# A change to a kernel

A Trainium2 kernel in raw Bass. Each change is traced through the code before it is run; then its result is given, and at the end why.

## The inputs

From the reference program:

~~~python
kernel_name = 'mk_flamingo_gated_d2_seqx_r4_d26c5f'
~~~

The reference program's inputs, by name, type and shape:

~~~text
x: float32 [1, 2048, 256]
ctx_1024: float32 [1, 1601, 256]
mask_BxS2_bk0: bool [1, 1601]
g_xattn: float32 [2]
g_ffn: float32 [2]
L0_xattn_g1: float32 [256]
L0_xattn_b1: float32 [256]
L0_xattn_g2: float32 [256]
L0_xattn_b2: float32 [256]
L0_xattn_Wq: float32 [256, 1024]
L0_xattn_Wkv: float32 [256, 2048]
L0_xattn_Wout: float32 [1024, 256]
L0_ffn_router_w: float32 [256, 8]
L0_ffn_router_b: float32 [8]
L0_ffn_W1: float32 [8, 256, 128]
L0_ffn_b1: float32 [8, 128]
L0_ffn_W2: float32 [8, 128, 256]
L0_ffn_b2: float32 [8, 256]
L1_xattn_Wq: float32 [256, 256]
L1_xattn_bq: float32 [256]
L1_xattn_Wk: float32 [256, 256]
L1_xattn_bk: float32 [256]
L1_xattn_Wv: float32 [256, 256]
L1_xattn_bv: float32 [256]
L1_xattn_Wo: float32 [256, 256]
L1_xattn_bo: float32 [256]
L1_ffn_w_gate: float32 [1024, 256]
L1_ffn_w_up: float32 [1024, 256]
L1_ffn_w_down: float32 [256, 1024]
~~~

## The kernel

This version passes the check below. Parts that the changes do not touch are left out, as marked.

~~~python
import concourse.bass as bass
from concourse import mybir
from contextlib import ExitStack
FP32 = mybir.dt.float32
FP16 = mybir.dt.float16
BF16 = mybir.dt.bfloat16
ALU = mybir.AluOpType
ACT = mybir.ActivationFunctionType
AX = mybir.AxisListType
P = 128
D = 256
DC = D // P
TOK = 2048
NX = TOK // P
CTX = 1601
NCT = -(-CTX // P)
CTXP = NCT * P
CTX_LAST = CTX - (NCT - 1) * P
QB = 512
NU = TOK // QB
HALF = P // 2
EPS = 1e-5
WSCALE = 16.0
# ... lines 24 to 28 left out
def wait(eng, sem, value):
    if not isinstance(value, int) or value > 0:
        eng.wait_ge(sem, value)
def split_even(n, parts):
    return [(j + 1) * n // parts - j * n // parts for j in range(parts)]
class Semaphores:
    def __init__(self, nc, tag):
        self.nc, self.tag, self.all = nc, tag, []
    def __call__(self, name):
        self.all.append(self.nc.alloc_semaphore(f"{self.tag}_{name}"))
# ... lines 39 to 47 left out
def allocate(nc, ctx):
    m = Memory()
    def sb(name, shape, dt=FP32):
        return ctx.enter_context(nc.sbuf_tensor(name, shape, dt))
# ... lines 52 to 56 left out
    m.ident = sb("ident", [P, P])
    m.tg = sb("tanh_gates", [P, 4])
    m.slot = [ctx.enter_context(nc.psum_tensor(f"slot{n}", [P, 1024], FP32)) for n in range(2)]
    m.bank = [ctx.enter_context(nc.psum_tensor(f"bank{n}", [P, 512], FP32)) for n in range(2)]
    m.wide = ctx.enter_context(nc.psum_tensor("wide", [P, 1024], FP32))
    return m
def stage_setup(nc, m, x_in, gates_in):
    with Semaphores(nc, "setup") as sem, ExitStack() as ctx:
# ... lines 65 to 70 left out
        def _(sp):
# ... lines 72 to 75 left out
        def _(pool):
# ... lines 77 to 81 left out
        def _(act):
            act.wait_ge(gates_sem, 16)
            nc.scalar.activation(m.tg[:, :], gates[:, :], ACT.Tanh)
def stage_norm(nc, m, tag, src, nt, hi=None, lo=None, norms=1, affine=None, load=None, rows=None):
    groups = [list(range(a, min(a + 4, nt))) for a in range(0, nt, 4)] if rows is None else []
    with Semaphores(nc, tag) as sem, ExitStack() as ctx:
        def sb(name, shape, dt=FP32):
            return ctx.enter_context(nc.sbuf_tensor(f"{tag}_{name}", shape, dt))
# ... lines 90 to 100 left out
        turned, y_ready, hi_done, lo_done = sem("turned"), sem("y_ready"), sem("hi_done"), sem("lo_done")
# ... lines 102 to 106 left out
        def _(sp):
# ... lines 108 to 115 left out
        def _(dve):
# ... lines 117 to 144 left out
        def _(act):
# ... lines 146 to 151 left out
            for g, tiles in enumerate(groups):
                w = len(tiles) * P
                for c in range(DC):
# ... lines 155 to 160 left out
                    else:
                        nc.scalar.activation(y[:, n % 2, 0:w], m.slot[n % 2][:, 0:w], ACT.Identity,
                                             bias=gb[:, 1, c:c + 1], scale=gb[:, 0, c:c + 1]).then_inc(y_ready, 1)
                    act.wait_ge(y_ready, n + 1)
                    nc.scalar.activation(hi[:, c, g * 512:g * 512 + w], y[:, n % 2, 0:w], ACT.Copy).then_inc(hi_done, 1)
        @block.tensor
        def _(pe):
            for g, tiles in enumerate(groups):
                pe.wait_ge(normed, (norms - 1) * nt + tiles[-1] + 1)
                for c in range(DC):
# ... lines 171 to 173 left out
                    for j, t in enumerate(tiles):
                        last = nc.tensor.transpose(m.slot[n % 2][:, j * P:(j + 1) * P], xn[:, t, c * P:(c + 1) * P],
                                                   m.ident[:, :])
                    last.then_inc(turned, 1)
class Attention:
    def __init__(self, name, latents, head, heads, q_scale, biased, gate):
        self.name = name
        self.latents = latents
        self.head = head
        self.heads = heads
        self.pitch = P // heads
        self.groups = 16 // heads
        self.stacked = head < HALF
        self.q_scale = q_scale
        self.biased = biased
        self.gate = gate
        self.ring = 8 if self.stacked else 5
        self.nl = NX if latents else 0
        self.nt = self.nl + NCT
# ... lines 193 to 195 left out
        self.vgroups = [list(range(a, min(a + 4, self.nt))) for a in range(0, self.nt, 4)]
        self.qblock = P // heads
        self.nblock = QB // self.qblock
        self.mchunks = [(a, 512, False) for a in range(0, self.nl * P, 512)]
        self.mchunks += [(a, CTXP // 4, True) for a in range(0, CTXP, CTXP // 4)]
# ... lines 201 to 209 stand in the diff
    NKQ = NK + NU
    MS = a.msteps
    G, PITCH, QW, NB, RP = a.heads, a.pitch, a.qblock, a.nblock, a.ring
    PAIRS = G // 2
    NS = NT * PAIRS
    STEPS, TILES = NU * NS, NU * NT
    n_pass = 1 if a.stacked else 2
    with Semaphores(nc, a.name) as sem, ExitStack() as ctx:
        def sb(name, shape, dt=FP32):
            return ctx.enter_context(nc.sbuf_tensor(f"{a.name}_{name}", shape, dt))
        nb = 2 if a.biased else 0
        w_st = sb("w_staged", [P, 3 * DC * P + nb])
# ... lines 222 to 227 left out
        wo = sb("wo", [P, D])
        y = sb("y", [P, RY, 512])
        kn_hi, kn_lo = sb("kn_hi", [P, KEYS], FP16), sb("kn_lo", [P, KEYS], FP16)
        qn_hi, qn_lo = sb("qn_hi", [P, TOK], FP16), sb("qn_lo", [P, TOK], FP16)
        kmask = sb("k_masked", [P, CTXP], FP16)
# ... lines 233 to 240 stand in the diff
        prob = sb("prob", [P, RP, 2 * QB])
        if not a.stacked:
# ... lines 243 to 252 stand in the diff
        mbias = sb("mask_bias", [P, NT])
        if a.biased:
            qk_bias, bscale = sb("qk_bias", [P, 2]), sb("bias_scale", [P, 2])
            bv = sb("bv", [P, a.groups, P])
            bo = sb("bo", [P, D])
            bos = sb("bo_gated", [P, D])
        w_loaded, w_split, wo_loaded = sem("w_loaded"), sem("w_split"), sem("wo_loaded")
        split16, wscale_set = sem("w_scaled"), sem("wscale_set")
        mask_loaded, bias_loaded = sem("mask_loaded"), sem("bias_loaded")
        zeros_set, prep = sem("zeros_set"), sem("prep")
        proj_done, proj_read = sem("proj_done"), sem("proj_read")
        y_used, y_hi = sem("y_used"), sem("y_hi")
        next_ready, kmask_part = sem("next_ready"), sem("kmask_part")
        k_laid = [sem(f"k_laid{c}") for c in range(len(a.kparts))]
        q_laid = [sem(f"q_laid{u}") for u in range(NU)]
        scores_ready, probs_ready, av_done = sem("scores_ready"), sem("probs_ready"), sem("av_done")
# ... lines 269 to 301 stand in the diff
            return groups_before(it) if a.biased else it * NKQ
        @block.sync
        def _(sp):
            sp.dma_start(w_st[:, :], w_in[0, :, :]).then_inc(w_loaded, 16)
            sp.dma_start(valid_u8[:, :], mask_in[0][0:1, :].broadcast_to([P, CTXP])).then_inc(mask_loaded, 16)
            sp.dma_start(mcol_u8[:, :], mask_in[1]).then_inc(mask_loaded, 16)
            if a.biased:
                sp.dma_start(bv[:, :, :].rearrange("p n c -> p (n c)"), bv_in[0:1, :].broadcast_to([P, a.groups * P])).then_inc(bias_loaded, 16)
# ... lines 310 to 329 stand in the diff
                c = slice(lo * P, hi * P)
                for h in range(G):
                    r = slice(h * PITCH, h * PITCH + a.head)
                    if a.stacked:
                        parts = [(k_op[h][0][0:a.head, c], kn_hi[r, c]),
                                 (k_op[h][0][a.head:2 * a.head, c], kn_hi[r, c]),
                                 (k_op[h][0][2 * a.head:3 * a.head, c], kn_lo[r, c])]
                    else:
                        parts = [(k_op[h][0][0:HALF, c], kn_hi[r, c]), (k_op[h][0][HALF:P, c], kn_hi[r, c]),
                                 (k_op[h][1][0:HALF, c], kn_lo[r, c])]
                    for dst, src in parts:
# ... lines 341 to 364 stand in the diff
            pair(0, first=True)
            with sp.Fori(0, a.groups - 1) as i:
                pair(i)
            pair(a.groups - 1, last=True)
        @block.gpsimd
        def _(pool):
            def split(n):
                scale = wscale[:, 0:1].broadcast_to([P, 3 * DC * P])
                pool.wait_ge(w_loaded, n * 16 + 16)
                nc.gpsimd.tensor_tensor(w_hi[:, :], w_st[:, 0:3 * DC * P], scale, ALU.mult)
                if a.biased:
                    nc.gpsimd.tensor_tensor(qk_bias[:, :], w_st[:, 3 * DC * P:], bscale[:, :], ALU.mult)
# ... lines 377 to 398 stand in the diff
                nc.gpsimd.memset(bscale[:, 0:1], a.q_scale)
            nc.gpsimd.memset(w16[:, 0:1], 0.0).then_inc(wscale_set, 1)
            pool.wait_ge(wscale_set, 1)
            split(0)
            pool.wait_ge(proj_read, NKQ)
# ... lines 404 to 411 stand in the diff
                g0, y0 = groups_before(it), y_before(it)
                n = 0
                if kq:
                    for j in range(NKQ):
                        w = a.kchunks[j][1] if j < NK else QB
                        act.wait_ge(proj_done, g0 + n + 1)
                        wait(act, y_used, y0 + n - RY + 1)
                        src = bank_of(n)[:, 0:w]
                        scale = (1.0 if j < NK else a.q_scale) / WSCALE
                        if a.biased:
                            b = qk_bias[:, 1:2] if j < NK else qk_bias[:, 0:1]
                            nc.scalar.activation(y[:, n % RY, 0:w], src, ACT.Identity, bias=b, scale=scale).then_inc(proj_read, 1)
                        else:
                            nc.scalar.activation(y[:, n % RY, 0:w], src, ACT.Copy, scale=scale).then_inc(proj_read, 1)
                        n += 1
                if values:
                    for tiles in a.vgroups:
                        w = len(tiles) * P
                        act.wait_ge(proj_done, g0 + n + 1)
                        src = bank_of(n)[:, 0:w]
                        if a.biased:
                            wait(act, y_used, y0 + n - RY + 1)
                            nc.scalar.activation(y[:, n % RY, 0:w], src, ACT.Copy, scale=1.0 / WSCALE).then_inc(proj_read, 1)
                        else:
# ... lines 436 to 450 stand in the diff
                        slot = slots.index(("scores", u, t))
                        nc.scalar.activation(prob[:, k % RP, :], m.slot[slot % 2][:, :], ACT.Exp,
                                             bias=mbias[:, t // PAIRS:t // PAIRS + 1]).then_inc(probs_ready, 1)
            act.wait_ge(prep, 1)
            project(0, True, False)
# ... lines 456 to 461 stand in the diff
            link_sem = sem("dve_chain")
            def link(ins):
                chain[0] += 1
                ins.then_inc(link_sem, 1)
# ... lines 466 to 474 stand in the diff
            for h in range(G):
                for op, v in ((k_op, 1.0), (q_op, 0.0)):
# ... lines 477 to 485 stand in the diff
            if a.biased:
                dve.wait_ge(bias_loaded, 32)
                ones_cols = bv[:, :, :].rearrange("p n (h c) -> p (n h) c", c=PITCH)[:, :, PITCH // 2:]
                link(nc.vector.memset(ones_cols, 1.0))
                link(nc.vector.tensor_scalar(bos[:, :], bo[:, :], m.tg[:, a.gate:a.gate + 1], None, ALU.mult))
# ... lines 491 to 508 stand in the diff
                        nc.vector.tensor_copy(hi[:, c0:c0 + w], y[:, n % RY, 0:w]).then_inc(y_hi, 1)
                        dve.wait_ge(y_hi, it * NKQ + j + 1)
                        nc.vector.tensor_tensor(lo[:, c0:c0 + w], y[:, n % RY, 0:w], hi[:, c0:c0 + w], ALU.subtract).then_inc(y_used, 1)
                        if key and not a.kchunks[j][2]:
                            b0 = c0 - NL * P
                            km = kmask[:, b0:b0 + w]
                            nc.vector.scalar_tensor_tensor(km, hi[:, c0:c0 + w], k0[:, 0:1], valid[:, b0:b0 + w],
                                                           ALU.subtract, ALU.mult).then_inc(kmask_part, 1)
                            dve.wait_ge(kmask_part, it * (NK - NL // 4) + (j - NL // 4) + 1)
# ... lines 518 to 526 left out
                if values and a.biased:
                    for tiles in a.vgroups:
                        w = len(tiles)
                        dve.wait_ge(proj_read, g0 + n + 1)
                        row = bv[:, pair_v:pair_v + 1, :] if isinstance(pair_v, int) else bv[:, bass.ds(pair_v, 1), :]
                        nc.vector.tensor_tensor(val[:, tiles[0]:tiles[-1] + 1, :],
                                                y[:, n % RY, 0:w * P].rearrange("p (t c) -> p t c", c=P),
                                                row.broadcast_to([P, w, P]), ALU.add).then_inc(y_used, 1)
                        n += 1
            def max_step(it, u, s):
                c, j = s // NB, s % NB
                w = a.mchunks[c][1]
                if s == 0:
                    wait(dve, neg_ready, it * NU + u)
                dve.wait_ge(max_ready, it * NU * MS + u * MS + s + 1)
                nc.vector.reduce_max(part_max[:, j:j + 1, c], wide[s % 2][:, 0:w], AX.X).then_inc(max_used, 1)
            def max_of_unit(it, u):
                dve.wait_ge(max_used, it * NU * MS + (u + 1) * MS)
# ... lines 545 to 562 stand in the diff
                else:
# ... lines 564 to 629 stand in the diff
                g0 = groups_before(it)
                n = 0
                pe.wait_ge(w_split, it + 1)
                if kq:
                    for j in range(NKQ):
                        key = j < NK
# ... lines 636 to 638 left out
                        wait(pe, proj_read, g0 + n - 3 if n >= 4 else 0)
# ... lines 640 to 645 left out
                        ins.then_inc(proj_done, 1)
                        n += 1
                if values:
                    for tiles in a.vgroups:
                        wait(pe, proj_read, g0 + n - 3 if n >= 4 else 0)
# ... lines 651 to 657 left out
                        ins.then_inc(proj_done, 1)
                        n += 1
                return n
            max_before = [None, None]
            def max_step(it, u, s):
                c, j = s // NB, s % NB
                first, w, masked = a.mchunks[c]
                if u == 0 and s == 0:
                    pe.wait_ge(next_ready, it + 1)
                wait(pe, *wide_free(it, s % 2))
                src = (kmask if masked else kn_hi)[:, first:first + w]
                nc.tensor.matmul(wide[s % 2][:, 0:w], qdiag[:, u * NB + j, :, :].rearrange("p h q -> p (h q)"), src,
                                 start=True, stop=True).then_inc(max_ready, 1)
                max_before[s % 2] = (max_used, u * MS + s + 1)
# ... lines 672 to 694 stand in the diff
                free_slot(i, k, groups)
                for z in range(2):
                    h = first_head + z
# ... lines 698 to 708 stand in the diff
                pe.wait_ge(probs_ready, i * STEPS + k + PAIRS)
                for h in range(G):
                    r = slice(h * PITCH, (h + 1) * PITCH)
# ... lines 712 to 782 stand in the diff
    with Semaphores(nc, "moe") as sem, ExitStack() as ctx:
        def sb(name, shape, dt=FP32):
            return ctx.enter_context(nc.sbuf_tensor(f"moe_{name}", shape, dt))
        rw, rw_h, rw_l = sb("rw", [P, DC, NE]), sb("rw_hi", [P, DC, NE], FP16), sb("rw_lo", [P, DC, NE], FP16)
        w1, w1_h, w1_l = sb("w1", [P, DC, NE, EF]), sb("w1_hi", [P, DC, NE, EF], FP16), sb("w1_lo", [P, DC, NE, EF], FP16)
# ... lines 788 to 807 left out
        step_used, out_used = sem("step_used"), sem("out_used")
# ... lines 809 to 816 left out
        def _(sp):
# ... lines 818 to 826 left out
        def _(pool):
# ... lines 828 to 831 left out
        def _(act):
# ... lines 833 to 853 left out
        def _(dve):
            chain = [0]
            def link(ins):
                chain[0] += 1
                ins.then_inc(dvec, 1)
                dve.wait_ge(dvec, chain[0])
# ... lines 860 to 892 left out
            def residual(b):
                dve.wait_ge(step_used, (b + 1) * NE)
                for z in range(2):
                    xs = m.x[:, 4 * b + 2 * z:4 * b + 2 * z + 2, :].rearrange("p t d -> p (t d)")
                    ins = nc.vector.scalar_tensor_tensor(xs, obank(b, z), tgs[:, 0:1], xs, ALU.mult, ALU.add)
                ins.then_inc(out_used, 1)
# ... lines 899 to 909 left out
        def _(pe):
# ... lines 911 to 919 left out
            def first(n):
# ... lines 921 to 932 left out
            def spread(n):
# ... lines 934 to 973 left out
def stage_quantised(nc, m, xn, gate, wg_in, wu_in, wd_in):
    KF = FF // P
    with Semaphores(nc, "ffn") as sem, ExitStack() as ctx:
        def sb(name, shape, dt=FP32):
            return ctx.enter_context(nc.sbuf_tensor(f"ffn_{name}", shape, dt))
        wf = [sb(f"w{n}", [P, 2048]) for n in range(3)]
        wq = [sb(f"wq{n}", [P, 2048], BF16) for n in range(3)]
        ones = sb("ones", [P, P])
# ... lines 982 to 990 left out
        w_loaded, dvec, wsum_done, wmean_done, wq_done = sem("w_loaded"), sem("dve_chain"), sem("wsum_done"), sem("wmean_done"), sem("wq_done")
# ... lines 992 to 997 left out
        def _(sp):
# ... lines 999 to 1002 left out
        def _(dve):
            chain = [0]
            def link(ins):
                chain[0] += 1
                ins.then_inc(dvec, 1)
                dve.wait_ge(dvec, chain[0])
# ... lines 1009 to 1035 left out
            def residual(t):
                dve.wait_ge(down_ready, t + 1)
                nc.vector.scalar_tensor_tensor(m.x[:, t, :], m.bank[1][:, 0:D], hdq[:, t % 2:t % 2 + 1], m.x[:, t, :], ALU.mult, ALU.add).then_inc(x_done, 1)
# ... lines 1039 to 1067 left out
        def _(act):
# ... lines 1069 to 1078 left out
        def _(pe):
# ... lines 1080 to 1123 left out
def stage_context(nc, m, ctxt_in):
    with Semaphores(nc, "context") as sem, ExitStack() as ctx:
# ... lines 1126 to 1131 left out
        def _(sp):
            sp.dma_start(c32[:, :, 0:CTX], ctxt_in.rearrange("(c p) t -> p c t", p=P)).then_inc(loaded, 16)
        @block.gpsimd
        def _(pool):
            nc.gpsimd.memset(c32[:, :, CTX:CTXP], 0.0).then_inc(padded, 1)
        @block.vector
        def _(dve):
# ... lines 1139 to 1145 left out
def stage_store(nc, m, out):
    with Semaphores(nc, "store") as sem, ExitStack() as ctx:
# ... lines 1148 to 1150 left out
        def _(sp):
            sp.dma_start(out.rearrange("(t p) d -> p t d", p=P), m.x[:, :, :]).then_inc(stored, 16)
            sp.wait_ge(stored, 16)
def flamingo_kernel(nc, t, out, stages=4):
    with ExitStack() as ctx:
        m = allocate(nc, ctx)
        stage_setup(nc, m, t["x"], t["gates"])
        if stages >= 1:
            with nc.sbuf_tensor("ctx_rows", [P, NCT, D], FP32) as rows:
# ... lines 1160 to 1170 left out
        if stages >= 4:
            with nc.sbuf_tensor("xn_rows", [P, NX, D], FP32) as rows:
# ... lines 1173 to 1233 left out
~~~

## The check

Each version is built for the chip and then run in the instruction-level simulator with its race detector on. The run must end, and the outputs must be finite and agree with the reference within bounds. A version can fail by a data race, a semaphore race, a deadlock, NaN or inf, wrong values, a read of memory that it has not written, or a refusal by the build. The simulator fills memory that was never written with NaN and refuses most reads of bytes that still belong to an earlier tile. The race detector takes semaphore waits and drains, with what follows from them, as order. Queue order serves between TensorE's matmuls and transposes, except in the row-tile case below; on another engine it does not order a compute instruction's write after an earlier compute instruction's read, whatever the distance. It also counts as data races, when nothing orders them, two engines on one PSUM bank and 32-partition quadrant, reads included; two matmuls from different row tiles of one tiling mode into one bank and quadrant; and two Pool instructions in which different Q7 cores both read or both write the same 16 partitions, the cores being counted from each operand's start partition. A wait on an engine's compute instruction covers its earlier compute instructions. Most reads of SBUF or PSUM bytes last written under another tensor's name are refused, padding included.

## Change 1, to the kernel above

~~~diff
--- before.py
+++ after.py
@@ -201,9 +201,13 @@
         self.msteps = len(self.mchunks) * self.nblock
         n = 4 if latents else 2
         self.kparts = [(j * self.nt // n, (j + 1) * self.nt // n) for j in range(n)]
-        self.pool_tiles = [t for t in range(self.nt) if t * 17 // 29 != (t + 1) * 17 // 29] if not self.stacked else []
+        self.pool_tiles = [t for t in range(self.nt) if t * 20 // 29 != (t + 1) * 20 // 29] if not self.stacked else []
         self.dve_tiles = [t for t in range(self.nt) if t not in self.pool_tiles] if not self.stacked else []
-        self.raw_after, self.den_after, self.turn_after, self.out_after = (2, 5, 8, 12) if self.stacked else (0, 2, 4, 6)
+        if self.stacked:
+            self.raw_at, self.den_after, self.att_at, self.out_after = 3, 4, 10, 14
+        else:
+            self.raw_at, self.den_after, self.att_at, self.out_after = 2, 4, 10, 13
+        self.turn_after, self.res_at = 7, self.out_after + 2
 def stage_attention(nc, m, a, w_in, wo_in, mask_in, bv_in=None, bo_in=None):
     NT, NL, KEYS = a.nt, a.nl, a.keys
     NK, NV = len(a.kchunks), len(a.vgroups)
@@ -233,8 +237,7 @@
         qdiag = sb("q_diag", [P, TOK // QW, G, QW], FP16)
         part_max = sb("part_max", [P, NB, len(a.mchunks)])
         neg_max = sb("neg_max", [P, NB])
-        shift = sb("shift", [NB, G, QB], FP16)
-        diag = sb("diag", [NB, NB, QW])
+        shift = sb("shift", [NB, P], FP16)
         k_op = [[sb(f"k_op{h}{n}", [P, KEYS], FP16) for n in range(n_pass)] for h in range(G)]
         q_op = [[sb(f"q_op{h}{n}", [P, TOK], FP16) for n in range(n_pass)] for h in range(G)]
         val = sb("val", [P, NT, P])
@@ -243,10 +246,10 @@
             acc_v, acc_p = sb("acc_v", [P, 2, 2 * QB]), sb("acc_p", [P, 2, 2 * QB])
             ones = sb("ones", [P, HALF])
         else:
-            raw = sb("raw", [P, QB])
             spread = sb("spread", [P, P])
         rden = sb("rden", [P, QB])
         att = sb("att", [P, QB])
+        gated = sb("gated", [P, 2 * QB])
         valid_u8 = sb("valid_u8", [P, CTXP], mybir.dt.uint8)
         valid = sb("valid", [P, CTXP], FP16)
         mcol_u8 = sb("mcol_u8", [P, NCT], mybir.dt.uint8)
@@ -269,33 +272,38 @@
         added_v, added_p = sem("added_v"), sem("added_p")
         raw_ready = sem("raw_ready")
         den_ready, den_used = sem("den_ready"), sem("den_used")
-        att_ready, out_ready, out_used = sem("att_ready"), sem("out_ready"), sem("out_used")
+        att_ready, out_ready = sem("att_ready"), sem("out_ready")
+        gated_ready, res_added = sem("gated_ready"), sem("res_added")
         max_ready, max_used = sem("max_ready"), sem("max_used")
-        neg_ready, neg_turned, shift_ready = sem("neg_ready"), sem("neg_turned"), sem("shift_ready")
+        neg_ready, neg_turned = sem("neg_ready"), sem("neg_turned")
+        shift_ready, shift_laid = sem("shift_ready"), sem("shift_laid")
         block = ctx.enter_context(nc.Block())
         def summed(tiles, i, u, n):
-            return (i * NU + u) * (len(tiles) - 1) + n
+            return (i * NU + u) * (len(tiles) - 1) + n + 1
+        def place(i, u):
+            return i * NU + u + 1
         wide = [m.wide[:, n * 512:(n + 1) * 512] for n in range(2)]
         slots = []
         for u in range(NU):
             for t in range(NS):
                 slots.append(("scores", u, t))
-                if u and t == a.den_after:
-                    slots.append(("den", u - 1, 0))
-                if u and t == a.out_after:
-                    slots.append(("out", u - 1, 0))
-        slots.append(("den", NU - 1, 0))
-        slots.append(("out", NU - 1, 0))
-        places = split_even(MS, NS)
+                if t == a.den_after:
+                    slots.append(("den", u, 0))
+                if t == a.out_after:
+                    slots.append(("out", u, 0))
+        rooms = [(t, z) for t in range(NS) for z in range(3) if z < 2 or t % PAIRS == PAIRS - 1]
+        taken = split_even(MS, len(rooms))
+        room = dict(zip(rooms, taken))
+        places = [sum(room.get((t, z), 0) for z in range(3)) for t in range(NS)]
         def bank_of(n):
             return m.slot[(n // 2) % 2][:, (n % 2) * 512:(n % 2) * 512 + 512]
         def consumed(k, i):
             kind, u, t = slots[k]
             if kind == "scores":
                 return probs_ready, i * STEPS + u * NS + t + 1
-            if kind == "den":
-                return den_used, i * NU + u + 1
-            return out_used, i * NU + u + 2
+            return (den_used if kind == "den" else gated_ready), place(i, u)
+        def turned(i, u):
+            return (i + 1, u - 1) if u else (i, NU - 1)
         def groups_before(it):
             return it * NKQ + (it - 1) * NV if not isinstance(it, int) or it else 0
         def y_before(it):
@@ -310,20 +318,27 @@
                 sp.dma_start(bo[:, :], bo_in[0:1, :].broadcast_to([P, D])).then_inc(bias_loaded, 16)
             sp.wait_ge(zeros_set, 1)
             def lay_q(u, i, it):
-                sp.wait_ge(shift_ready, u + 1 if it is None else it * NU + u + 1)
+                if it is not None and u == NU - 1:
+                    sp.wait_ge(scores_ready, (i + 1) * STEPS)
+                elif it is not None:
+                    sp.wait_ge(shift_ready, it * NU + u + 1)
                 c = slice(u * QB, (u + 1) * QB)
                 for h in range(G):
                     r = slice(h * PITCH, h * PITCH + a.head)
                     if a.stacked:
                         parts = [(q_op[h][0][0:a.head, c], qn_hi[r, c]),
                                  (q_op[h][0][a.head:2 * a.head, c], qn_lo[r, c]),
-                                 (q_op[h][0][2 * a.head:3 * a.head, c], qn_hi[r, c]),
-                                 (q_op[h][0][HALF:HALF + NB, c], shift[:, h, :])]
+                                 (q_op[h][0][2 * a.head:3 * a.head, c], qn_hi[r, c])]
                     else:
                         parts = [(q_op[h][0][0:HALF, c], qn_hi[r, c]), (q_op[h][0][HALF:P, c], qn_lo[r, c]),
-                                 (q_op[h][1][0:HALF, c], qn_hi[r, c]), (q_op[h][1][HALF:HALF + NB, c], shift[:, h, :])]
+                                 (q_op[h][1][0:HALF, c], qn_hi[r, c])]
                     for dst, src in parts:
                         sp.dma_start(dst, src).then_inc(q_laid[u], 16)
+            def lay_shift(u, it):
+                sp.wait_ge(shift_ready, it * NU + u + 1)
+                for h in range(G):
+                    dst = q_op[h][-1][HALF:HALF + 1, u * QB:(u + 1) * QB].rearrange("o (j q) -> o j q", q=QW)
+                    sp.dma_start(dst, shift[:, h * QW:(h + 1) * QW]).then_inc(shift_laid, 16)
             def lay_k(n, i, it):
                 lo, hi = a.kparts[n]
                 wait(sp, scores_ready, i * STEPS + (NU - 1) * NS + hi * PAIRS if it is not None else 0)
@@ -341,24 +356,29 @@
                         sp.dma_start(dst, src).then_inc(k_laid[n], 16)
             def pair(i, first=False, last=False):
                 it = None if first else i + 1
+                if not last:
+                    sp.wait_ge(w_split, 1 if first else i + 2)
+                    sp.wait_ge(zeros_set, 1)
+                    sp.dma_start(w_st[:, :], w_in[1 if first else i + 2, :, :]).then_inc(w_loaded, 16)
                 if not first:
-                    sp.wait_ge(proj_done, groups_before(i + 1) + 1)
+                    lay_shift(NU - 1, i)
+                    sp.wait_ge(out_ready, place(i, 0))
                     sp.wait_ge(zeros_set, 1)
                     sp.dma_start(wo[:, :], wo_in[i, :, :]).then_inc(wo_loaded, 16)
                 if last:
                     return
-                sp.wait_ge(w_split, 1 if first else i + 2)
-                sp.wait_ge(zeros_set, 1)
-                sp.dma_start(w_st[:, :], w_in[1 if first else i + 2, :, :]).then_inc(w_loaded, 16)
                 sp.wait_ge(next_ready, 1 if first else i + 2)
                 if first:
                     for n in range(len(a.kparts)):
                         lay_k(n, 0, None)
                     for u in range(NU):
                         lay_q(u, 0, None)
+                    for u in range(NU - 1):
+                        lay_shift(u, 0)
                 else:
                     for u in range(NU - 1):
                         lay_q(u, i, it)
+                        lay_shift(u, it)
                     for n in range(len(a.kparts)):
                         lay_k(n, i, it)
                     lay_q(NU - 1, i, it)
@@ -377,22 +397,41 @@
                 nc.gpsimd.tensor_tensor(w16[:, :], w_st[:, 0:3 * DC * P], scale, ALU.mult).then_inc(split16, 1)
                 pool.wait_ge(split16, n + 1)
                 nc.gpsimd.tensor_tensor(w_lo[:, :], w16[:, :], w_hi[:, :], ALU.subtract).then_inc(w_split, 1)
+            def divide(i, u):
+                pool.wait_ge(raw_ready, place(i, u))
+                pool.wait_ge(den_used, place(i, u))
+                nc.gpsimd.tensor_tensor(att[:, :], att[:, :], rden[:, :], ALU.mult).then_inc(att_ready, 1)
+            def residual(i, u):
+                pool.wait_ge(gated_ready, place(i, u))
+                pool.wait_ge(res_added, place(i, u))
+                o = (u - 1) % NU
+                xs = m.x[:, 4 * o:4 * o + 4, :].rearrange("p t d -> p (t d)")
+                nc.gpsimd.tensor_tensor(xs, gated[:, :], xs, ALU.add).then_inc(res_added, 1)
+            def add(i, u, t):
+                n, k = a.pool_tiles.index(t) - 1, u * NT + t
+                if n < 0:
+                    return
+                if n == 0 and u:
+                    pool.wait_ge(den_ready, place(i, u - 1))
+                pool.wait_ge(probs_ready, i * STEPS + k + 1)
+                if n == 0:
+                    before = prob[:, (u * NT + a.pool_tiles[0]) % RP, :]
+                else:
+                    before = acc_p[:, u % 2, :]
+                    pool.wait_ge(added_p, summed(a.pool_tiles, i, u, n))
+                nc.gpsimd.tensor_tensor(acc_p[:, u % 2, :], before, prob[:, k % RP, :], ALU.add).then_inc(added_p, 1)
             def pair(i, last=False):
                 for u in range(NU):
-                    if u == 0 and not last:
-                        pool.wait_ge(proj_read, groups_before(i + 2))
-                        split(i + 2)
-                    for n, t in enumerate(a.pool_tiles[1:]):
-                        k = u * NT + t
-                        if n == 0 and u >= 2:
-                            pool.wait_ge(den_ready, i * NU + u - 1)
-                        pool.wait_ge(probs_ready, i * STEPS + k + 1)
-                        if n == 0:
-                            before = prob[:, (u * NT + a.pool_tiles[0]) % RP, :]
-                        else:
-                            before = acc_p[:, u % 2, :]
-                            pool.wait_ge(added_p, summed(a.pool_tiles, i, u, n))
-                        nc.gpsimd.tensor_tensor(acc_p[:, u % 2, :], before, prob[:, k % RP, :], ALU.add).then_inc(added_p, 1)
+                    for t in range(NS):
+                        if u == 1 and t == 0 and not last:
+                            pool.wait_ge(proj_read, groups_before(i + 2))
+                            split(i + 2)
+                        if t == a.att_at:
+                            divide(i, u)
+                        if t == a.res_at:
+                            residual(i, u)
+                        if t in a.pool_tiles:
+                            add(i, u, t)
             nc.gpsimd.memset(wscale[:, :], WSCALE)
             if a.biased:
                 nc.gpsimd.memset(bscale[:, 1:2], 1.0)
@@ -404,8 +443,9 @@
             split(1)
             with pool.Fori(0, a.groups - 1) as i:
                 pair(i)
-            if a.pool_tiles:
-                pair(a.groups - 1, last=True)
+            pair(a.groups - 1, last=True)
+            divide(a.groups, 0)
+            residual(a.groups, 0)
         @block.scalar
         def _(act):
             def project(it, kq, values):
@@ -436,15 +476,28 @@
                             dst = val[:, tiles[0]:tiles[-1] + 1, :].rearrange("p t c -> p (t c)")
                             nc.scalar.activation(dst, src, ACT.Copy, scale=1.0 / WSCALE).then_inc(proj_read, 1)
                         n += 1
+            def take_raw(i, u):
+                act.wait_ge(av_done, (i * NU + u) * NT + 1)
+                nc.scalar.activation(att[:, :], m.bank[(u - 1) % 2][:, :], ACT.Copy).then_inc(raw_ready, 1)
+            def gate_outputs(i, u, slot):
+                act.wait_ge(out_ready, place(i, u))
+                nc.scalar.activation(gated[:, :], m.slot[slot][:, :], ACT.Copy, scale=m.tg[:, a.gate:a.gate + 1]).then_inc(gated_ready, 1)
             def pair(i, last=False):
                 project(i + 1, not last, True)
+                if not a.stacked:
+                    act.wait_ge(added_p, summed(a.pool_tiles, i, 0, 0))
+                    act.wait_ge(added_v, summed(a.dve_tiles, i, 0, 0))
                 for u in range(NU):
                     for t in range(NS):
                         k = u * NS + t
+                        if t == a.raw_at:
+                            take_raw(i, u)
+                        if t == a.out_after + 1:
+                            gate_outputs(i, u, slots.index(("out", u, 0)) % 2)
                         act.wait_ge(scores_ready, i * STEPS + k + 1)
                         if k >= RP:
                             o = (k - RP) // PAIRS
-                            act.wait_ge(av_done, i * TILES + o + 1)
+                            act.wait_ge(av_done, i * TILES + o + 2)
                             for tiles, added in ((a.pool_tiles, added_p), (a.dve_tiles, added_v)):
                                 if o % NT in tiles:
                                     act.wait_ge(added, summed(tiles, i, o // NT, max(tiles.index(o % NT), 1)))
@@ -456,6 +509,8 @@
             with act.Fori(0, a.groups - 1) as i:
                 pair(i)
             pair(a.groups - 1, last=True)
+            take_raw(a.groups, 0)
+            gate_outputs(a.groups, 0, 1)
         @block.vector
         def _(dve):
             chain = [0]
@@ -466,9 +521,12 @@
                 dve.wait_ge(link_sem, chain[0])
             nc.vector.memset(mbias[:, :], 0.0)
             nc.vector.memset(qdiag[:, :, :, :], 0.0)
-            nc.vector.memset(att[:, :], 0.0)
+            nc.vector.memset(wo[:, :], 0.0)
+            nc.vector.memset(m.bank[1][:, :], 1.0)
             if not a.stacked:
                 nc.vector.memset(ones[:, :], 1.0)
+                nc.vector.memset(acc_v[:, 1, :], 1.0)
+                nc.vector.memset(acc_p[:, 1, :], 1.0)
             if a.stacked:
                 row = m.ident[:, :].rearrange("p (g c) -> p g c", c=PITCH)[:, :, PITCH // 2:PITCH // 2 + 1]
                 nc.vector.tensor_copy(spread[:, :].rearrange("p (g c) -> p g c", c=PITCH), row.broadcast_to([P, G, PITCH]))
@@ -477,9 +535,8 @@
                     t = op[h][-1]
                     lo = 0 if a.stacked else HALF
                     link(nc.vector.memset(t[lo:P, :], 0.0))
-                    link(nc.vector.memset(t[HALF:HALF + NB, :], v))
+                    link(nc.vector.memset(t[HALF:HALF + 1, :], v))
             nc.vector.memset(rden[:, :], 0.0).then_inc(zeros_set, 1)
-            link(nc.vector.tensor_copy(diag[:, :, :], m.ident[0:NB, 0:NB].rearrange("p (j o) -> p j o", o=1).broadcast_to([NB, NB, QW])))
             dve.wait_ge(mask_loaded, 32)
             nc.vector.tensor_copy(valid[:, :], valid_u8[:, :])
             link(nc.vector.tensor_scalar(mbias[:, NL:NT], mcol_u8[:, :], -1.0, -MASKED, ALU.add, ALU.mult))
@@ -491,18 +548,21 @@
                 for t in range(NX):
                     ins = nc.vector.tensor_tensor(m.x[:, t, :], m.x[:, t, :], bos[:, :], ALU.add)
                 link(ins)
-            nc.vector.memset(rden[:, :], 0.0).then_inc(prep, 1)
-            nc.vector.memset(att[:, :], 0.0).then_inc(out_used, 1)
+            nc.vector.memset(rden[:, 0:1], 0.0).then_inc(prep, 1)
+            nc.vector.memset(rden[:, 1:2], 0.0).then_inc(av_done, 1)
+            nc.vector.memset(rden[:, 2:3], 0.0).then_inc(added_p, 1)
+            nc.vector.memset(rden[:, 3:4], 0.0).then_inc(added_v, 1)
+            nc.vector.memset(rden[:, 4:5], 0.0).then_inc(res_added, 1)
             def project(it, kq, values, pair_v):
                 g0, y0 = groups_before(it), y_before(it)
                 n = 0
                 if kq:
                     for c in range(len(a.kparts)):
                         wait(dve, k_laid[c], it * 16 * 3 * G)
-                    for u in range(NU):
-                        wait(dve, q_laid[u], it * 16 * 4 * G)
                     for j in range(NKQ):
                         key = j < NK
+                        if not key:
+                            wait(dve, q_laid[j - NK], it * 16 * 3 * G)
                         c0, w = a.kchunks[j][:2] if key else ((j - NK) * QB, QB)
                         hi, lo = (kn_hi, kn_lo) if key else (qn_hi, qn_lo)
                         dve.wait_ge(proj_read, g0 + n + 1)
@@ -545,18 +605,14 @@
                 nc.vector.tensor_reduce(neg_max[:, :], part_max[:, :, :], AX.X, ALU.max, negate=True).then_inc(neg_ready, 1)
             def shift_of_unit(it, u):
                 dve.wait_ge(neg_turned, it * NU + u + 1)
-                if u:
-                    dve.wait_ge(q_laid[u - 1], (it + 1) * 16 * 4 * G)
-                rows = wide[0][0:NB, 0:P].rearrange("j (h o q) -> j h o q", h=G, o=1).broadcast_to([NB, G, NB, QW])
-                for h in range(G):
-                    ins = nc.vector.tensor_tensor(shift[:, h, :].rearrange("j (k q) -> j k q", q=QW), rows[:, h], diag[:, :, :], ALU.mult)
-                ins.then_inc(shift_ready, 1)
+                wait(dve, shift_laid, (it * NU + u) * 16 * G)
+                nc.vector.tensor_copy(shift[:, :], wide[0][0:NB, 0:P]).then_inc(shift_ready, 1)
             def add(i, u, t):
                 if t not in a.dve_tiles[1:]:
                     return
                 n, k = a.dve_tiles.index(t) - 1, u * NT + t
-                if n == 0 and u >= 2:
-                    dve.wait_ge(den_ready, i * NU + u - 1)
+                if n == 0 and u:
+                    dve.wait_ge(den_ready, place(i, u - 1))
                 dve.wait_ge(probs_ready, i * STEPS + k + 1)
                 if n == 0:
                     before = prob[:, (u * NT + a.dve_tiles[0]) % RP, :]
@@ -564,66 +620,48 @@
                     before = acc_v[:, u % 2, :]
                     dve.wait_ge(added_v, summed(a.dve_tiles, i, u, n))
                 nc.vector.tensor_tensor(acc_v[:, u % 2, :], before, prob[:, k % RP, :], ALU.add).then_inc(added_v, 1)
-            def take_raw(i, u):
-                dve.wait_ge(av_done, i * TILES + (u + 1) * NT)
-                nc.vector.tensor_copy(raw[:, :], m.bank[u % 2][:, :]).then_inc(raw_ready, 1)
-            def normalise(i, u):
-                dve.wait_ge(den_ready, i * NU + u + 1)
-                nc.vector.reciprocal(rden[:, :], m.slot[slots.index(("den", u, 0)) % 2][:, 0:QB]).then_inc(den_used, 1)
-                dve.wait_ge(den_used, i * NU + u + 1)
-                if not a.stacked:
-                    dve.wait_ge(av_done, i * TILES + (u + 1) * NT)
-                sums = raw if a.stacked else m.bank[u % 2]
-                nc.vector.tensor_tensor(att[:, :], sums[:, :], rden[:, :], ALU.mult).then_inc(att_ready, 1)
-            def residual(i, u):
-                dve.wait_ge(out_ready, i * NU + u + 1)
-                dve.wait_ge(out_used, i * NU + u + 1)
-                xs = m.x[:, 4 * u:4 * u + 4, :].rearrange("p t d -> p (t d)")
-                nc.vector.scalar_tensor_tensor(xs, m.slot[slots.index(("out", u, 0)) % 2][:, :], m.tg[:, a.gate:a.gate + 1], xs,
-                                               ALU.mult, ALU.add).then_inc(out_used, 1)
+            def invert(i, u, slot, piece):
+                if piece == 0:
+                    dve.wait_ge(den_ready, place(i, u))
+                c = slice(piece * P, (piece + 1) * P)
+                ins = nc.vector.reciprocal(rden[:, c], m.slot[slot][:, c])
+                if piece == QB // P - 1:
+                    ins.then_inc(den_used, 1)
             def pair(i, last=False):
                 project(i + 1, not last, True, i)
                 for u in range(NU):
                     s = 0
                     for t in range(NS):
-                        if u and t == a.raw_after and a.stacked:
-                            take_raw(i, u - 1)
-                        if u and t == a.den_after + 1:
-                            normalise(i, u - 1)
-                        if u and t == a.out_after + 1:
-                            residual(i, u - 1)
+                        if 0 <= t - a.den_after - 1 < QB // P:
+                            invert(i, u, slots.index(("den", u, 0)) % 2, t - a.den_after - 1)
+                        if t == a.turn_after + 1 and not (last and u):
+                            shift_of_unit(*turned(i, u))
                         if not last:
                             for _ in range(places[t]):
                                 max_step(i + 1, u, s)
                                 s += 1
-                            if u and t == a.turn_after:
-                                shift_of_unit(i + 1, u - 1)
-                        if a.stacked:
-                            continue
-                        if t:
-                            add(i, u, t - 1)
-                        elif u:
-                            add(i, u - 1, NT - 1)
+                        if not a.stacked:
+                            if t:
+                                add(i, u, t - 1)
+                            elif u:
+                                add(i, u - 1, NT - 1)
                     if not last:
                         max_of_unit(i + 1, u)
-                if a.stacked:
-                    take_raw(i, NU - 1)
-                else:
+                if not a.stacked:
                     add(i, NU - 1, NT - 1)
-                normalise(i, NU - 1)
-                if not last:
-                    shift_of_unit(i + 1, NU - 1)
-                residual(i, NU - 1)
             k0 = kn_hi
             project(0, True, False, 0)
             for u in range(NU):
                 for s in range(MS):
                     max_step(0, u, s)
                 max_of_unit(0, u)
-                shift_of_unit(0, u)
+                if u < NU - 1:
+                    shift_of_unit(0, u)
             with dve.Fori(0, a.groups - 1) as i:
                 pair(i)
             pair(a.groups - 1, last=True)
+            for piece in range(QB // P):
+                invert(a.groups, 0, 0, piece)
         @block.tensor
         def _(pe):
             def project(it, kq, values):
@@ -672,23 +710,24 @@
             def wide_free(it, bank):
                 held = max_before[bank]
                 if held is None:
-                    return shift_ready, it * NU
+                    return max_used, it * NU * MS
                 sem_, n = held
                 return sem_, it * (NU * MS if sem_ is max_used else NU) + n
-            def turn(it, u):
-                pe.wait_ge(neg_ready, it * NU + u + 1)
+            def turn(group, u, it, count):
+                pe.wait_ge(neg_ready, group * NU + u + 1)
                 wait(pe, *wide_free(it, 0))
                 nc.tensor.transpose(wide[0][0:NB, 0:P], neg_max[:, :], m.ident[:, :]).then_inc(neg_turned, 1)
-                max_before[0] = (shift_ready, u + 1)
+                max_before[0] = (shift_ready, count)
             def free_slot(i, k, groups):
                 if k >= 2:
                     pe.wait_ge(*consumed(k - 2, i))
                 elif k == 0:
                     pe.wait_ge(proj_read, groups)
-            def scores(i, u, s, k, groups):
+            def scores(i, u, s, k, groups, beside):
                 t, first_head = s // PAIRS, s % PAIRS * 2
                 if s == 0:
-                    pe.wait_ge(q_laid[u], (i + 1) * 16 * 4 * G)
+                    pe.wait_ge(q_laid[u], (i + 1) * 16 * 3 * G)
+                    pe.wait_ge(shift_laid, (i * NU + u + 1) * 16 * G)
                 for n, (lo, _) in enumerate(a.kparts):
                     if u == 0 and s == lo * PAIRS:
                         pe.wait_ge(k_laid[n], (i + 1) * 16 * 3 * G)
@@ -698,11 +737,11 @@
                     for n in range(n_pass):
                         ins = nc.tensor.matmul(m.slot[k % 2][:, z * QB:(z + 1) * QB], k_op[h][n][:, t * P:(t + 1) * P],
                                                q_op[h][n][:, u * QB:(u + 1) * QB], start=(n == 0), stop=(n == n_pass - 1))
-                ins.then_inc(scores_ready, 1)
+                    if z:
+                        ins.then_inc(scores_ready, 1)
+                    beside(z)
             def values(i, u, t, groups):
                 k = (u * NT + t) * PAIRS
-                if t == 0 and u >= 2:
-                    pe.wait_ge(att_ready, i * NU + u - 1)
                 if k == 0:
                     if a.biased:
                         pe.wait_ge(y_used, groups)
@@ -712,71 +751,68 @@
                     ins = nc.tensor.matmul(m.bank[u % 2][r, :], val[:, t, r], prob[:, (k + h // 2) % RP, h % 2 * QB:(h % 2 + 1) * QB],
                                            start=(t == 0), stop=(t == NT - 1), tile_position=(0, h * PITCH))
                 ins.then_inc(av_done, 1)
-            def sums(i, u, k):
-                free_slot(i, k, 0)
+            def sums(i, u, slot):
                 if a.stacked:
-                    pe.wait_ge(raw_ready, i * NU + u + 1)
-                    nc.tensor.matmul(m.slot[k % 2][:, 0:QB], spread[:, :], raw[:, :], start=True, stop=True).then_inc(den_ready, 1)
+                    pe.wait_ge(raw_ready, place(i, u))
+                    nc.tensor.matmul(m.slot[slot][:, 0:QB], spread[:, :], att[:, :], start=True, stop=True).then_inc(den_ready, 1)
                     return
-                pe.wait_ge(added_v, summed(a.dve_tiles, i, u + 1, 0))
-                pe.wait_ge(added_p, summed(a.pool_tiles, i, u + 1, 0))
+                pe.wait_ge(added_v, summed(a.dve_tiles, i, u, 0))
+                pe.wait_ge(added_p, summed(a.pool_tiles, i, u, 0))
                 for h in range(2):
                     for n, acc in enumerate((acc_v, acc_p)):
-                        ins = nc.tensor.matmul(m.slot[k % 2][h * HALF:(h + 1) * HALF, 0:QB], ones[:, :], acc[:, u % 2, h * QB:(h + 1) * QB],
-                                               start=(n == 0), stop=(n == 1))
+                        ins = nc.tensor.matmul(m.slot[slot][h * HALF:(h + 1) * HALF, 0:QB], ones[:, :],
+                                               acc[:, (u - 1) % 2, h * QB:(h + 1) * QB], start=(n == 0), stop=(n == 1))
                 ins.then_inc(den_ready, 1)
-            def outputs(i, u, k):
-                free_slot(i, k, 0)
-                if u == 0:
+            def outputs(i, u, slot):
+                if u == 1:
                     pe.wait_ge(wo_loaded, i * 16 + 16)
-                pe.wait_ge(att_ready, i * NU + u + 1)
+                pe.wait_ge(att_ready, place(i, u))
                 for j in range(QB // P):
-                    ins = nc.tensor.matmul(m.slot[k % 2][:, j * D:(j + 1) * D], att[:, j * P:(j + 1) * P], wo[:, :], start=True, stop=True)
+                    ins = nc.tensor.matmul(m.slot[slot][:, j * D:(j + 1) * D], att[:, j * P:(j + 1) * P], wo[:, :], start=True, stop=True)
                 ins.then_inc(out_ready, 1)
             def pair(i, last=False):
                 max_before[:] = [None, None]
-                pe.wait_ge(out_used, i * NU + 1)
                 project(i + 1, not last, True)
                 groups = groups_before(i + 1) + (0 if last else NKQ) + NV
                 k = 0
                 for u in range(NU):
-                    s = 0
+                    step = [0]
                     for t in range(NS):
-                        scores(i, u, t, k, groups)
+                        def beside(z):
+                            for _ in range(room.get((t, z), 0) if not last else 0):
+                                max_step(i + 1, u, step[0])
+                                step[0] += 1
+                        scores(i, u, t, k, groups, beside)
                         k += 1
-                        if not last and places[t]:
-                            max_step(i + 1, u, s)
-                            s += 1
                         if t % PAIRS == PAIRS - 1:
                             if t >= PAIRS:
                                 values(i, u, t // PAIRS - 1, groups)
                             elif u:
                                 values(i, u - 1, NT - 1, groups)
-                        for _ in range(places[t] - 1 if not last else 0):
-                            max_step(i + 1, u, s)
-                            s += 1
-                        if u and t == a.den_after:
-                            sums(i, u - 1, k)
+                            beside(2)
+                        if t == a.den_after:
+                            free_slot(i, k, groups)
+                            sums(i, u, k % 2)
                             k += 1
-                        if u and t == a.out_after:
-                            outputs(i, u - 1, k)
+                        if t == a.out_after:
+                            free_slot(i, k, groups)
+                            outputs(i, u, k % 2)
                             k += 1
-                        if u and t == a.turn_after and not last:
-                            turn(i + 1, u - 1)
+                        if t == a.turn_after and not (last and u):
+                            turn(*turned(i, u), i + 1, u)
                 values(i, NU - 1, NT - 1, groups)
-                sums(i, NU - 1, k)
-                k += 1
-                if not last:
-                    turn(i + 1, NU - 1)
-                outputs(i, NU - 1, k)
+            pe.wait_ge(prep, 1)
             project(0, True, False)
             for u in range(NU):
                 for s in range(MS):
                     max_step(0, u, s)
-                turn(0, u)
+                if u < NU - 1:
+                    turn(0, u, 0, u + 1)
             with pe.Fori(0, a.groups - 1) as i:
                 pair(i)
             pair(a.groups - 1, last=True)
+            sums(a.groups, 0, 0)
+            outputs(a.groups, 0, 1)
 def stage_experts(nc, m, gate, rw_in, rb_in, w1_in, b1_in, w2_in, b2_in):
     NB = TOK // QB
     STEPS = NB * NE
~~~

### Trace

1. The hunks, in order:
- Constants: `pool_tiles` uses 20/29; `raw_at, den_after, att_at, out_after` are 3,4,10,14 stacked and 2,4,10,13 otherwise; `turn_after` is 7, `res_at` is out_after+2.
- Buffers: `shift` shrinks to [NB, P], `diag` and `raw` go, `gated` [P, 1024] is added.
- Semaphores: `out_used` goes; `gated_ready`, `res_added`, `shift_laid` come. `summed` gains 1, `place` is new. `slots` holds den and out in every unit. `rooms`, `room` and `places` spread the max steps.
- SP: the shift rows move into `lay_shift`; the w_st and wo loads are reordered.
- Pool: `divide`, `residual`, and `add` in a t loop.
- ACT: `take_raw`, `gate_outputs`, and new ring counts.
- DVE: primer memsets and increments; `invert` in four pieces; `normalise` and `residual` go.
- PE: `beside(z)` places max steps; den and out belong to the previous unit; tail calls come after the loop.

2. Sizes. For a latents block with two heads: NT = 16+13 = 29, PAIRS = 1, NS = 29, QW = 64, NB = 8. `mchunks` has 4+4 = 8 entries, so MS = 64. For a stacked block with four heads and no latents: NT = 13, PAIRS = 2, NS = 26, NB = 16, four mchunks, MS = 64.

3. Do the primed counters agree? `summed(tiles,i,u,n)` = (i*NU+u)*(len-1)+n+1, and DVE gives one first increment to `added_p` and `added_v`. At (0,0,0) the wait is 1. After the first add the value is 2, which n = 1 waits for. `sums(i,u)` waits for every add through the previous unit and reads parity (u-1)%2. At u = 0 of the first pair that is parity 1, filled by `memset(acc_v[:, 1, :], 1.0)` and its acc_p twin. Agreed.

4. Can the primer on `av_done` be mixed up with PE's increments? PE's first `values` follows its max steps, which wait `next_ready` from DVE work behind the primer. The two are ordered. `take_raw` waits (i*NU+u)*NT+1, all values of earlier units plus the primer. `act.wait_ge(av_done, i * TILES + o + 2)` is also right.

5. Is m.bank[u%2] safe when unit u overwrites it? Its reader is `take_raw(i,u-1)`, ahead of unit u's exps on ACT. `values(i,u,0)` waits `probs_ready` for one of those exps, which covers the earlier ACT read. For (0,0) bank 1 holds the 1.0 memset.

6. Is the removed `pe.wait_ge(out_used, i * NU + 1)` missed by `project`? The last `values` of a pair waits `probs_ready` at (i+1)*STEPS, so both slots have been read by the exps. The u = 3 out slot is covered by `free_slot` two places on. Closed there.

7. Ring with 20 pool tiles: the DVE tiles are 0,3,6,9,12,16,19,22,25. Exp t = 5 reuses tile 0's place and waits the add of tile 3, which DVE makes at its t = 4. No stall from this alone.

8. Now the den slot. The `slots` list for u = 0 runs: indices 0..4 are scores t = 0..4, index 5 is den, index 6 is scores t = 5, index 7 is scores t = 6. On PE, after scores t = 4 (k = 4), `free_slot(i, k, groups)` and `sums(i, u, k % 2)` use k = 5, slot 1. Scores t = 5 use k = 6 and wait for scores t = 4 to be consumed. Scores t = 6 use k = 7, and `pe.wait_ge(*consumed(k - 2, i))` gives consumed(5) = (`den_used`, place(0,0)) = (`den_used`, 1). This wait stands before the z loop, so before any `beside` of t = 6.

9. Who raises `den_used`? Only `invert`, at `if piece == QB // P - 1: ins.then_inc(den_used, 1)`, piece 3. DVE calls it when `0 <= t - a.den_after - 1 < QB // P`: piece 0 at t = 5, piece 1 at t = 6, piece 2 at t = 7, piece 3 at t = 8. There is no primer for `den_used`; the five at the end of preparation are prep, av_done, added_p, added_v and res_added. So DVE must pass its iterations 5, 6 and 7 first.

10. What does DVE wait for in iteration 6? After `invert` piece 1 it runs `for _ in range(places[t]): max_step(i + 1, u, s)`, each with `dve.wait_ge(max_ready, it * NU * MS + u * MS + s + 1)`. Is places[6] zero? With PAIRS = 1 every t has three rooms, 87 in all. Rooms 18, 19, 20 belong to t = 6. `split_even(64, 87)`: 18*64//87 = 13, 19*64//87 = 13, 20*64//87 = 14, 21*64//87 = 15, so the rooms hold 0, 1, 1. places[6] = 2.

11. Could PE have issued those steps earlier? Its `beside` calls at t <= 5 issue exactly the steps of rooms 0..17, which are 13. DVE likewise takes 13 by the end of its t = 5, then asks for the 14th. The 14th lies in room (6,1), behind the `free_slot` that waits `den_used` ≥ 1. DVE blocks on `max_ready` before piece 3, and PE blocks on `den_used` before the 14th step. Neither queue can overtake: DVE waits sit in its one stream, and PE's sequencer is stopped in front of the scores. This is a cycle of two.

12. Does the stacked block avoid it? den_after is also 4, so t = 6 again has k = 7 and waits den. Rooms number 52+13 = 65; those of t = 6 are indices 15 and 16, each holding 1 (15*64//65 = 14, 16*64//65 = 15, 17*64//65 = 16). places[6] = 2, the same cycle.

13. Is it reached? `pair(i)` under Fori has last = False and runs first at i = 0, u = 0. den(0,0) needs only its `free_slot` (scores t = 3 consumed) and the primed sums or `raw_ready`, so it is issued, and then the stop comes. Something earlier might refuse: the `lay_shift` destination viewed as [1, NB, QW] against a source [NB, QW] has equal element counts, and the Trainium skill does not say how the builder treats the differing rank. The destination stays in one partition and the source takes partitions from dim 0, which is legal. The reordered SP loads wait w_split or out_ready, both reached in the ordinary run.

14. Weighing: the cycle comes in the first pair of the first attention block on every schedule, since each wait needs an increment placed behind the other. No data race was found before that point. A refusal of the new DMA shape is a small possibility. The forecast is a hang: PE at scores t = 6 waiting `den_used`, DVE at its t = 6 waiting `max_ready`.

Verdict before the run: it deadlocks (chance of passing: 3 in 100).

### Result

The version deadlocked.

~~~text
DeadlockException: Deadlock detected!
simulate(): machine quiescent with 14 timeline(s) still parked — deadlock:
  Core 0: DVE waits for PE, PE waits for DVE.
  The program has branches, so an instruction said to be still to come may never run.
  Core 0: DVE is stuck at I-4101 (TensorReduce, kernel.py:602): a0_max_ready (Sem135) is 269 and must be >= 270. PE I-6420 (Matmult, kernel.py:707) adds 1 on each pass of its loop, and PE is stuck in that loop at I-6536; 255 more instructions would add to it.
  Core 0: PE is stuck at I-6536 (Matmult, kernel.py:738): a0_den_used (Sem130) is 0 and must be >= 1. DVE I-4124 (Reciprocal, kernel.py:627) would add 1, but comes 11 instructions after I-4101, where DVE is stuck; 8 more instructions would add to it.
  Core 0: SP is stuck at I-652 (DMACopy, kernel.py:341): a0_shift_ready (Sem139) is 3 and must be >= 4. DVE I-4135 (TensorCopy, kernel.py:609) would add 1, but comes 14 instructions after I-4101, where DVE is stuc
~~~

## Trying a fix

Steps 8 to 12 found it: DVE lacks the 270th `a0_max_ready` (256 from the first group plus 14), while PE waits `a0_den_used` >= 1 before scores t = 6. All four pieces must precede DVE's t = 6 max steps; two per iteration keep them spread.

~~~diff
--- before.py
+++ after.py
@@ -633,6 +633,7 @@
                     s = 0
                     for t in range(NS):
-                        if 0 <= t - a.den_after - 1 < QB // P:
-                            invert(i, u, slots.index(("den", u, 0)) % 2, t - a.den_after - 1)
+                        for piece in range(QB // P):
+                            if t == a.den_after + 1 + piece // 2:
+                                invert(i, u, slots.index(("den", u, 0)) % 2, piece)
                         if t == a.turn_after + 1 and not (last and u):
                             shift_of_unit(*turned(i, u))
~~~

DVE now inverts pieces 0 and 1 at t = 5, and 2 and 3 at t = 6 ahead of its max steps, so `den_used` rises without the 14th step of the unit. The stacked block shares the line. The out slot waits on ACT and Pool only, and the turn at t = 7 meets DVE at t = 8. No count or buffer changes. The main risk is a race that the early stop hid in the tail, the residuals or the second block. Chance of passing: 77 in 100.

The patched version passed the check.

The pass confirms the repair in the simulator, both blocks together; the patched version was not run on a chip. It cures the fault and gives up part of the spreading: two iterations instead of four. "The out slot waits on ACT and Pool only" is false: `divide` waits for `den_used`, which DVE raises. The stacked block was not tested alone.

## Why change 1 failed

The deciding rule comes from the code: each wait needs an increment queued behind the other. By the skill pages VectorE is strict FIFO and matmuls keep program order, so a chip would hang as well (not run).

The passing kernel had a den slot too, but one whole reciprocal in `normalise` at `t == a.den_after + 1`, ahead of that iteration's max steps, freed it before scores two tiles on.

The trace in hindsight. The forecast of a hang was right, and steps 8 to 11 decided it; they hold on a recount, and the message confirms them. Step 12's room totals 14, 15, 16 hold too, though the stacked cycle has no run of its own.

Step 13 left open whether the builder takes the `lay_shift` destination of differing rank; the program was built and simulated, so the build accepts it.

The trace did not name a second wait between the pieces. In the block with two heads, tile 6 is a DVE tile, and `add(i, u, t - 1)` at t = 7 waits for its exp, which needs the scores that PE holds back. Keeping max steps out of rooms t = 6 and 7 would therefore not have sufficed there. In the patched version all pieces come before that add as well.

To carry over. When a consumer's work is split into pieces spread over later loop iterations and only the last piece releases a shared slot, list everything that engine must receive before the last piece. Then check that none of it depends, directly or through a third engine, on work that the producer issues behind its own wait for the slot.
